# A change to a kernel

A Trainium2 kernel in raw Bass. Each change is traced through the code before it is run; then its result is given, and at the end why.

## The inputs

From the reference program:

~~~python
kernel_name = 'mk_early_fusion_d1_tok_img768_r4_623f56'
~~~

The reference program's inputs, by name, type and shape:

~~~text
x: float32 [32, 3, 112, 112]
txt: float32 [32, 32, 192]
L0_tok_pl_w: float32 [192, 3, 16, 16]
L0_tok_pl_b: float32 [192]
L0_tok_pl_dw: float32 [192, 1, 3, 3]
L0_tok_pl_pw: float32 [192, 192, 1, 1]
L0_tok_pl_pwb: float32 [192]
L0_tok_pg_w1: float32 [192, 768, 1, 1]
L0_tok_pg_b1: float32 [192]
L0_tok_pg_dw: float32 [192, 1, 3, 3]
L0_tok_pg_pw: float32 [192, 192, 1, 1]
L0_tok_pg_pwb: float32 [192]
L0_tok_pg_w2: float32 [192, 192, 1, 1]
L0_tok_pg_b2: float32 [192]
L0_tok_alpha: float32 [1, 192, 1, 1]
L0_tok_f1_dw: float32 [192, 1, 3, 3]
L0_tok_f1_pw: float32 [192, 192, 1, 1]
L0_tok_f1_pwb: float32 [192]
L0_tok_f2_dw: float32 [192, 1, 3, 3]
L0_tok_f2_pw: float32 [192, 192, 1, 1]
L0_tok_f2_pwb: float32 [192]
L0_tok_f3_dw: float32 [192, 1, 3, 3]
L0_tok_f3_pw: float32 [192, 192, 1, 1]
L0_tok_f3_pwb: float32 [192]
L0_tok_ln_g: float32 [192]
L0_tok_ln_b: float32 [192]
L0_tok_cls: float32 [1, 1, 192]
L0_attn_w_norm1: float32 [192]
L0_attn_W_in: float32 [384, 192]
L0_attn_W_gate: float32 [384, 192]
L0_attn_W_xproj: float32 [128, 384]
L0_attn_W_dt: float32 [384, 96]
L0_attn_b_dt: float32 [384]
L0_attn_A_log: float32 [384, 16]
L0_attn_D_skip: float32 [384]
L0_attn_W_out: float32 [192, 384]
L0_attn_w_ffn_norm: float32 [192]
L0_attn_W_up: float32 [512, 192]
L0_attn_W_gate_ffn: float32 [512, 192]
L0_attn_W_down: float32 [192, 512]
L0_ffn_ln1_g: float32 [192]
L0_ffn_ln1_b: float32 [192]
L0_ffn_in_proj_w: float32 [576, 192]
L0_ffn_in_proj_b: float32 [576]
L0_ffn_out_proj_w: float32 [192, 192]
L0_ffn_out_proj_b: float32 [192]
L0_ffn_ln2_g: float32 [192]
L0_ffn_ln2_b: float32 [192]
L0_ffn_router_w: float32 [8, 192]
L0_ffn_router_b: float32 [8]
L0_ffn_w1: float32 [8, 192, 768]
L0_ffn_b1: float32 [8, 768]
L0_ffn_w2: float32 [8, 768, 192]
L0_ffn_b2: float32 [8, 192]
~~~

## The kernel

This version passes the check below. Parts that the changes do not touch are left out, as marked.

~~~python
import itertools
from contextlib import ExitStack
import numpy as np
import concourse.bass as bass
from concourse import mybir
F32 = mybir.dt.float32
BF16 = mybir.dt.bfloat16
I32 = mybir.dt.int32
ALU = mybir.AluOpType
ACT = mybir.ActivationFunctionType
AX = mybir.AxisListType
B = 32
D = 192
HD = D // 2
# ... lines 15 to 17 left out
S = 1 + PATCHES + TXT
# ... lines 19 to 22 left out
class Own:
    def __init__(self, eng, sem, base=0):
        self.eng, self.sem, self.base, self.n = eng, sem, base, 0
# ... lines 26 to 29 left out
    def need(self, n):
        self.eng.wait_ge(self.sem, self.base + n)
class Stage:
    pass
def stack(base, *tensors):
    at = {}
    for name, size in tensors:
        at[name] = base
        base += -(-size // 32) * 32
    return at, base
# ... lines 40 to 63 left out
V_N = 129
CH = 4
IM = B // CH
NP = IM * PATCHES
# ... lines 68 to 78 left out
def tokenizer(nc, ctx, at, ps, H, vec, ident, eye, xcol, w_pl, w_pg, had, pw_mix, w96, vecs, pwb_row, lng_row, lnb_row, cls_row, txt):
    if True:
        def sb(name, shape, dt=F32):
            return nc.alloc_sbuf_tensor_at(name, shape, dt, offset=at[name])
        sems = []
        def sem(name):
            sems.append(ctx.enter_context(nc.semaphore(name)))
            return sems[-1]
# ... lines 87 to 98 left out
        L2 = sb("L2", [HD, 2, CH, NP])
# ... lines 100 to 104 left out
        TWO, PAIRS = ROW * GRID + PATCHES, IM // 2
        T0 = P1[0:TWO].rearrange("p k n -> p (k n)")[:, 0:CH * PAIRS * D].rearrange("p (b c) -> p b c", b=CH * PAIRS)
        rows = sb("rows", [TWO, 3, D])
# ... lines 108 to 144 left out
        def dw(eng, own, src, dst, tiles, c, col, done, given=None, read=None, tap=tap, parts=TAP_PARTS):
            part = src.shape[0]
            for k in tiles:
                if given is not None:
                    eng.wait_ge(*given(k))
                for t in range(9):
                    if t == 8 and read is not None:
                        eng.wait_ge(*read(k))
                    w = vec[0:part, col + 9 * k + t:col + 9 * k + t + 1]
                    for a, b in parts:
                        cols = slice(a * GRID, b * GRID)
                        acc = flat(psF[0:part, cols])
# ... lines 157 to 160 left out
                        else:
                            i = eng.scalar_tensor_tensor(flat(dst[:, k, cols]) if t == 8 else acc, tap(src, k, c, t, a, b), w, acc,
# ... lines 163 to 165 left out
            eng.sem_inc(done, 1)
# ... lines 167 to 195 left out
        def tensor(pe, tail):
# ... lines 197 to 233 left out
            for w in range(WAVES):
# ... lines 235 to 279 left out
                if w == WAVES - 2:
                    pe.wait_ge(s_r1, CH)
                    tail("first gates")
# ... lines 283 to 298 left out
        def scalar(act, tail):
# ... lines 300 to 303 left out
            for k, row in enumerate((pwb_row, lng_row, lnb_row)):
                act.dma_start(rows[:, k, :], row.rearrange("(a c) -> a c", a=1).broadcast_to([TWO, D])).then_inc(s_rows, 16)
# ... lines 306 to 347 left out
            for w in range(WAVES):
# ... lines 349 to 363 left out
                if w < CH:
# ... lines 365 to 368 left out
                    for k in range(2):
                        act.activation(L2[:, k, w, :], psA[0:HD, k, 0:NP], ACT.Identity,
# ... lines 371 to 403 left out
                if w == WAVES - 2:
                    tail("first gates")
                if w == CH - 2:
                    diagonals()
        def vector(v, tail):
# ... lines 409 to 416 left out
            def take_rows(c):
                for n in range(c * FILLS, (c + 1) * FILLS):
                    v.wait_ge(s_f[2], n + 1)
                    v.tensor_tensor(T0[:, 2 * n:2 * n + 2, :], f3_bank[n % 2].rearrange("p (j c) -> p j c", j=2),
                                    rows[:, 0:1, :].broadcast_to([TWO, 2, D]), ALU.add).then_inc(s_t0, 1)
# ... lines 422 to 428 left out
                for b in range(c * PAIRS, (c + 1) * PAIRS):
                    i = own.did(v.scalar_tensor_tensor(T0[:, b, :], T0[:, b, :], mv[:, b, 0:1], rows[:, 1, :], ALU.subtract, ALU.mult))
                own.need(i)
            def norm_rows(c):
                v.wait_ge(s_rs, c + 1)
                for b in range(c * PAIRS, (c + 1) * PAIRS):
                    i = v.scalar_tensor_tensor(T0[:, b, :], T0[:, b, :], rs[:, b:b + 1], rows[:, 2, :], ALU.mult, ALU.add)
# ... lines 436 to 473 left out
            tail("last rows")
            norm_rows(CH - 1)
        def gpsimd(g, tail):
            own = Own(g, s_ownp)
            def roots(c):
                g.wait_ge(s_mv, (c + 1) * PAIRS)
                a = slice(c * PAIRS, (c + 1) * PAIRS)
# ... lines 481 to 498 left out
            for w in range(WAVES):
# ... lines 500 to 514 left out
                if 0 <= w - 2 < CH:
                    c = w - 2
                    g.wait_ge(s_r2, c + 1)
                    for k in range(2):
                        i = g.tensor_tensor(by_images(PF[2], k, c), L2[:, k, c, :].rearrange("p (r i c) -> p r i c", i=IM, r=GRID),
# ... lines 520 to 528 left out
G = 4
N = G * S
ROUNDS = B // G
INNER = 384
NI = INNER // 128
STATE = 16
FFN = 512
NF = FFN // 128
EXPERTS = 8
TILES = B * S * 2 // 128 + EXPERTS - 1
RW = 208
CAP = -(-B * S // 128) * 128
BUCKET_ROWS = EXPERTS * CAP + 8 * 128
def at_least(eng, sem, value):
    if not isinstance(value, int) or value > 0:
        eng.wait_ge(sem, value)
HEADS = 12
DH = 16
DFF = 768
KF = DFF // 128
# ... lines 549 to 551 left out
def attention_front(nc, ctx, at, ps, H, vec, ident, w_qk, w_v, w_ao, w_r, rows_c, cst):
    def sb(name, shape, dt=F32):
        return nc.alloc_sbuf_tensor_at(name, shape, dt, offset=at[name])
    def sem(name):
        return ctx.enter_context(nc.semaphore(name))
# ... lines 557 to 560 left out
    kB = sb("kB", [128, 2, 3, G, 4, S]); V = sb("V", [S, 2, G, HEADS, DH + 1]); XS = sb("XS", [S, 2, G, RW]); inc = sb("c_inc", [S, EXPERTS, G + 1])
# ... lines 562 to 568 left out
    def loads(sp):
        for dst, src in ((wqk, w_qk), (wv, w_v), (wao, w_ao), (wr, w_r), (cs, cst)):
            sp.dma_start(dst[:], src).then_inc(s_w, 16)
        sp.dma_start(bro[:], rows_c.rearrange("(a n) -> a n", a=1).broadcast_to([S, 2 * D + EXPERTS])).then_inc(s_w, 16)
# ... lines 573 to 604 left out
    def project(pe, name, m_, done):
        for k in range(2):
            mm = pe.matmul(ps[:, BANKS[name], 0:N], wqk[:, k, m_, :], x2T[:, k, :], start=k == 0, stop=k == 1)
        mm.then_inc(done, 1)
# ... lines 609 to 628 left out
    def keep_keys(act, j, par, m_, place):
        act.wait_ge(s_k, j * 3 + (m_ + 1))
        for h in range(4):
            c = slice(32 * h, 32 * h + 32)
# ... lines 633 to 652 left out
def mamba(nc, ctx, block, at, ps, tok, fr, H, vec, ident, w_zg, w_x, w_dt, a_log, w_o, w_ug, w_dn, bc_d, xs):
    if True:
        def sb(name, shape, dt=F32):
            return nc.alloc_sbuf_tensor_at(name, shape, dt, offset=at[name])
        def sem(name):
            return ctx.enter_context(nc.semaphore(name))
        mv = sb("b_mv", [S, B, 2]); root = sb("b_root", [S, 2, B]); nb = sb("b_nb", [S, 2, B]); negm = sb("b_negm", [S, B])
        st = sb("b_st", [S, IM, 6]); r1, r12, nb1, nb12 = root[:, 0, :], root[:, 1, :], nb[:, 0, :], nb[:, 1, :]
        wzg = sb("wzg", [128, 3, INNER]); wx = sb("wx", [128, NI, 128]); wdt = sb("wdt", [HD, INNER])
        wo = sb("wo", [128, NI, D]); wug = sb("wug", [128, 3, FFN]); wdn = sb("wdn", [128, NF, D])
        A = sb("A", [128, NI, STATE])
        zero = sb("b_zero", [128, RW])
        s_w = sem("b_w"); s_wA = sem("b_wA"); s_wo = sem("b_wo"); s_wug = sem("b_wug"); s_cst = sem("b_cst"); s_zero = sem("b_zs"); s_zf = sem("b_zf")
# ... lines 666 to 671 stand in the diff
        sg = sb("sg", [128, 2, N]); z = sb("z", [128, 2, NI * N]); dtin = sb("dtin", [HD, N])
# ... lines 673 to 679 stand in the diff
        ss = sb("b_ss", [S, G]); ms = sb("b_ms", [S, G]); rr = sb("b_rr", [S, G])
        SIDE, SIDE0, BANK_A, BANK_S, BANK_Y = 2, 6, 0, 2, 4
        HALF = NI * N // 2
        s_A = sem("b_A"); s_A2 = sem("b_A2"); s_r1 = sem("b_r1s")
        s_hn = sem("b_hn"); s_tr = sem("b_tr"); s_hT = sem("b_hT"); s_gt = sem("b_gt"); s_zi = sem("b_zi")
        s_sg = sem("b_sg"); s_z = sem("b_z"); s_xp = sem("b_xp"); s_dtin = sem("b_dtin")
# ... lines 686 to 692 stand in the diff
        hs = ps[:, BANK_S:BANK_S + 2, :].rearrange("p a b -> p (a b)")[:, 0:NI * N]
        PIECES = ((0, 0, 0, N), (0, 1, N, HALF), (1, 1, HALF, 2 * N), (1, 2, 2 * N, 3 * N))
        def f2(t):
            return t.rearrange("p a b -> p (a b)")
        SIDE_TILES = [("O0", 0, s_x1, 2, 1), ("O1", 0, s_x1, 2, 2), ("RT0", 1, s_hT, 2, 1), ("RT1", 1, s_hT, 2, 2),
                      ("RG0", 1, s_z, 3, 1), ("RI0", 1, s_z, 3, 1), ("RG1", 1, s_z, 3, 2), ("RI1", 1, s_z, 3, 2),
                      ("RG2", 1, s_z, 3, 3), ("RI2", 1, s_z, 3, 3), ("X", 1, s_dtin, 1, 1),
                      ("PT0", 0, s_hfT, 2, 1), ("PT1", 0, s_hfT, 2, 2), ("D0", 1, s_xd, 3, 1), ("D1", 1, s_xd, 3, 2),
                      ("D2", 1, s_xd, 3, 3), ("G0", 0, s_av, 4, 1), ("U0", 0, s_av, 4, 1),
                      ("G1", 0, s_av, 4, 2), ("U1", 0, s_av, 4, 2), ("G2", 0, s_av, 4, 3), ("U2", 0, s_av, 4, 3),
# ... lines 703 to 707 left out
        WIDE.update(N0=BANK_Y, N1=BANK_Y + 1)
# ... lines 709 to 712 left out
        def program(engine, scan_first, step, pre, post, ending, side_first=False, done=(), late=lambda: None):
# ... lines 714 to 722 left out
            for s in range(STATE):
                if s not in done:
# ... lines 725 to 728 left out
            late()
# ... lines 730 to 735 left out
                turn(last, 1, s, True, True, False)
            ending(last)
        @block.sync
        def _(sp):
            def tail(point):
                if point == "stages over":
                    for dst, src in ((wzg, w_zg), (wx, w_x), (wdt, w_dt)):
                        sp.dma_start(dst[:], src).then_inc(s_w, 16)
                if point == "last sums":
# ... lines 745 to 750 stand in the diff
                sp.wait_ge(s_BCs, j + 1)
                if j >= 2:
                    sp.wait_ge(s_bx, (j - 1) * STATE)
# ... lines 754 to 763 stand in the diff
                    sp.wait_ge(s_zero, 1)
# ... lines 765 to 777 stand in the diff
            def free(name, mine, other):
                n = PLACE[name]
                side = SIDE_TILES[n][1]
                for back in range(1, len(SIDE_TILES) // SIDE + 1):
                    k = n - SIDE * back
                    _, kind, s_free, per, at = SIDE_TILES[k]
                    index = mine if kind == side else other
                    if index is None:
                        continue
                    if k < 0:
# ... lines 788 to 791 left out
            def turn(src, names, done, mine, other):
                for k in range(2):
# ... lines 794 to 796 left out
                    mm.then_inc(done, 1)
            def pair(banks, w, x, m, done):
                c_ = slice(m * 128, (m + 1) * 128)
                for k in range(2):
                    pe.matmul(ps[:, banks[k], 0:N], w[:, k, c_], x[:, 0, :], start=True, stop=False)
                for k in range(2):
                    half = slice(64 * k, 64 * k + 64)
                    pe.matmul(ps[:, banks[k], 0:N], w[half, 2, c_], x[half, 1, :], start=False, stop=True).then_inc(done[k], 1)
            def step_size(name, m, j, other):
                free(name, j, other)
                pe.matmul(ps[:, bank(name), 0:N], wdt[:, m * 128:(m + 1) * 128], dtin[:], start=True, stop=True).then_inc(s_dtp, 1)
            def pre(j, par, s, other):
                if s == 2:
                    pe.wait_ge(s_hn, j + 1)
                    turn(hn, ("RT0", "RT1"), s_tr, j, other)
                if s in (3, 4, 5):
# ... lines 813 to 817 left out
                    pair((bank(f"RG{m}"), bank(f"RI{m}")), wzg, hT, m, (s_gt, s_zi))
                if s == 6:
                    pe.wait_ge(s_z, j * 3 + 3)
                    free("X", j, other)
                    for k in range(NI):
                        mm = pe.matmul(ps[:, bank("X"), 0:N], wx[:, k, :], z[:, par, k * N:(k + 1) * N],
                                       start=k == 0, stop=k == NI - 1)
# ... lines 825 to 831 left out
            def post(p, par, s, other):
                if s == 1:
                    pe.wait_ge(s_y, p + 1)
                    for h in range(2):
                        free(f"O{h}", p, other)
                        for q in range(2):
                            c = (2 * h + q) * S
                            for k in range(NI):
                                mm = pe.matmul(ps[0:S, bank(f"O{h}"), q * D:(q + 1) * D], y[:, k * N + c:k * N + c + S], wo[:, k, :],
                                               start=k == 0, stop=k == NI - 1)
# ... lines 842 to 859 left out
                        if not is_last(p):
                            free(f"N{h}", p, other)
                        for q in range(2):
                            c = (2 * h + q) * S
                            for k in range(NF):
                                mm = pe.matmul(ps[0:S, wide(f"N{h}", p), q * D:(q + 1) * D], av[:, k, c:c + S], wdn[:, k, :],
                                               start=k == 0, stop=k == NF - 1)
                        mm.then_inc(s_dn, 1)
            def first():
                pe.wait_ge(tok.s_t0, CH * IM // 4)
# ... lines 870 to 883 stand in the diff
                mm.then_inc(s_ys, 1)
            def step(i, par, s, last):
                add_y(i, par, s)
            def late():
                pe.wait_ge(s_wo, 32)
                pe.wait_ge(s_wug, 16)
            EARLY = (2, 3, 4)
            def tail(point):
                for s in {"first gates": (2, 3), "second gates": (4,)}[point]:
                    pre(0, 0, s, None)
# ... lines 894 to 918 left out
            program(pe, first, step, pre, post, ending, side_first=True, done=EARLY, late=late)
        @block.scalar
        def _(act):
            def keep_turned(dst, names, v_, done, kept, j):
                high = slice(64, 128)
                act.wait_ge(done, j * 2 + 1)
                act.activation(dst[:, 0, :], ps[:, bank(names[0]), 0:N], ACT.Identity, bias=0.0, scale=vec[:, v_:v_ + 1]).then_inc(kept, 1)
                act.wait_ge(done, j * 2 + 2)
                for rows in (high, slice(0, 64)):
                    a = act.activation(dst[rows, 1, :], ps[high, bank(names[1]), 0:N], ACT.Identity, bias=0.0, scale=vec[high, v_ + 1:v_ + 2])
# ... lines 929 to 932 left out
            def softplus_in(j, m):
                act.wait_ge(s_dtp, j * 3 + (m + 1))
                act.activation(rl[:, m, :], ps[:, bank(f"D{m}"), 0:N], ACT.Relu, bias=vec[:, V_B_DT + m:V_B_DT + m + 1])
                act.activation(ax[:, m, :], ps[:, bank(f"D{m}"), 0:N], ACT.Abs, bias=vec[:, V_B_DT + m:V_B_DT + m + 1]).then_inc(s_xd, 1)
            def logarithm(j):
                act.wait_ge(s_u, j + 1)
                act.activation(f2(lnw[:]), f2(u[:]), ACT.Ln, bias=1.0).then_inc(s_c1, 1)
            def pre(j, par, s, other):
                if s == 1:
                    if isinstance(j, int) and j == 0:
                        act.wait_ge(s_r1, 1)
                    for q in range(G):
                        h_, b = rows_of(j, q)
                        a = act.activation(hn[:, q, :], h_, ACT.Identity, bias=nb12[:, b], scale=r12[:, b])
                    a.then_inc(s_hn, 1)
                if s == 2:
                    keep_turned(hT, ("RT0", "RT1"), V_H_NORM, s_tr, s_hT, j)
                if s in (3, 4, 5):
# ... lines 951 to 954 left out
                    act.activation(sg[:, m % 2, :], ps[:, bank(f"RG{m}"), 0:N], ACT.Tanh, scale=0.5).then_inc(s_sg, 1)
                if s == 6:
                    act.wait_ge(s_xp, j + 1)
                    at_least(act, s_bd, j * 16)
                    act.activation(BCs[:], ps[96:96 + 2 * STATE, bank("X"), 0:N], ACT.Copy).then_inc(s_BCs, 1)
                    act.activation(dtin[:], ps[0:HD, bank("X"), 0:N], ACT.Copy).then_inc(s_dtin, 1)
# ... lines 961 to 963 left out
                if s == 9:
                    softplus_in(j, 2)
                    act.wait_ge(s_xd, j * 3 + 3)
                    act.activation(f2(u[:]), f2(ax[:]), ACT.Exp, scale=-1.0).then_inc(s_u, 1)
# ... lines 968 to 997 left out
            def decays(i, par, t):
                for h, parts in ((0, ((0, 0, G, 0), (1, 0, G // 2, N))), (1, ((1, G // 2, G, 0), (2, 0, G, N // 2)))):
                    at_least(act, s_scan, 2 * (i * STATE + t) + (h - 1))
# ... lines 1001 to 1007 left out
                    a.then_inc(s_ab, 1)
            def first():
# ... lines 1010 to 1018 left out
            def drain(p):
                act.wait_ge(s_ys, p * STATE + STATE)
                act.activation(y[:].rearrange("p (a n) -> p a n", a=2), ps[:, BANK_Y:BANK_Y + 2, 0:HALF], ACT.Copy).then_inc(s_y, 1)
            def step(i, par, s, last):
# ... lines 1023 to 1026 left out
                if s == 3 and isinstance(i, int) and i == 0:
                    act.wait_ge(s_bx, 1)
                    for m in range(NI):
                        a = act.activation(skip[:, m, :], ident[:], ACT.Copy, scale=vec[:, V_DSKIP + m:V_DSKIP + m + 1])
                    a.then_inc(s_skip, 1)
            def late():
                act.wait_ge(s_r1, CH)
            def tail(point):
                for s in {"first gates": (1, 2, 3), "second gates": (4,)}[point]:
# ... lines 1036 to 1054 left out
            program(act, first, step, pre, post, ending, side_first=True, done=(1, 2, 3, 4), late=late)
        @block.vector
        def _(v):
# ... lines 1058 to 1060 left out
            def chunk_stats(c):
                a = slice(c * IM, (c + 1) * IM)
# ... lines 1063 to 1074 left out
            def pre(j, par, s, other):
                if s in (3, 4, 5):
# ... lines 1077 to 1079 left out
                    v.scalar_tensor_tensor(z[:, par, m * N:(m + 1) * N], sg[:, m % 2, :], 1.0, ps[:, bank(f"RI{m}"), 0:N],
                                           ALU.add, ALU.mult).then_inc(s_z, 1)
                if s == 10 and isinstance(j, int) and j == 0:
                    v.wait_ge(s_u, 1)
                    v.tensor_scalar(f2(ax[:]), f2(u[:]), 1.0, -1.0, ALU.add, ALU.add).then_inc(s_w1, 1)
                    v.wait_ge(s_w1, 1)
                    v.tensor_tensor(f2(ax[:]), f2(u[:]), f2(ax[:]), ALU.subtract).then_inc(s_sp, 1)
                    v.wait_ge(s_sp, 1)
                    v.tensor_tensor(f2(ax[:]), f2(ax[:]), f2(rl[:]), ALU.add).then_inc(s_sp, 1)
# ... lines 1089 to 1091 left out
                    v.tensor_tensor(f2(dt[:, par]), f2(ax[:]), f2(lnw[:]), ALU.add).then_inc(s_dt, 1)
# ... lines 1093 to 1107 left out
                    v.scalar_tensor_tensor(av[:, m, :], th[:, m % 2, :], 0.5, ps[:, wide(f"U{m}", p), 0:N], ALU.mult, ALU.mult).then_inc(s_av, 1)
                if s in (14, 15):
                    h = s - 14
                    if h == 0:
                        v.wait_ge(s_add, p + 1)
                    v.wait_ge(s_dn, p * 2 + (h + 1))
                    v.tensor_tensor(H[:, bass.ds(p * G + 2 * h, 2), :], x1[:, 2 * h:2 * h + 2, :],
                                    ps[0:S, wide(f"N{h}", p), 0:2 * D].rearrange("p (j c) -> p j c", j=2), ALU.add).then_inc(s_H, 1)
            def scan(i, t):
                for h in range(2):
# ... lines 1118 to 1124 stand in the diff
            def first():
                v.sem_inc(s_left, 1)
                scan(0, 0)
# ... lines 1128 to 1136 stand in the diff
                if point == "last but one taps":
                    v.wait_ge(tok.s_cls, 32)
                    chunk_stats(0)
                    v.wait_ge(s_w, 48)
                    v.tensor_scalar(wzg[:, 1, :], wzg[:, 1, :], 0.5, None, ALU.mult)
                    v.tensor_scalar(wzg[64:128, 2, :], wzg[64:128, 2, :], 0.5, None, ALU.mult).then_inc(s_cst, 1)
                if point == "last wave":
                    v.wait_ge(tok.s_lr, CH - 1)
                    pre(0, 0, 3, None)
                if point == "last taps":
                    pre(0, 0, 4, None)
                if point == "last rows":
# ... lines 1149 to 1180 left out
            program(v, first, step, pre, post, ending, done=(3, 4, 5, 6))
        @block.gpsimd
        def _(g):
            def chunk_roots(c):
                a = slice(c * IM, (c + 1) * IM)
# ... lines 1186 to 1188 left out
                g.tensor_tensor(nb[:, :, a], root[:, :, a], negm[:, a].rearrange("p (a b) -> p a b", a=1).broadcast_to([S, 2, IM]),
                                ALU.mult).then_inc(s_r1, 1)
            def pre(j, par, s, other):
                if s in (10, 11) and isinstance(j, int) and j == 0:
                    return
                if s == 10:
                    g.tensor_scalar(f2(ax[:]), f2(u[:]), 1.0, -1.0, ALU.add, ALU.add).then_inc(s_w1, 1)
                    g.wait_ge(s_w1, j + 1)
                    g.tensor_tensor(f2(ax[:]), f2(u[:]), f2(ax[:]), ALU.subtract).then_inc(s_sp, 1)
                    g.wait_ge(s_sp, j * 2 + 1)
                    g.tensor_tensor(f2(ax[:]), f2(ax[:]), f2(rl[:]), ALU.add).then_inc(s_sp, 1)
                if s == 11:
                    g.wait_ge(s_c1, j + 1)
                    g.wait_ge(s_sp, j * 2 + 2)
                    g.tensor_tensor(f2(dt[:, par]), f2(ax[:]), f2(lnw[:]), ALU.add).then_inc(s_dt, 1)
                    g.wait_ge(s_dt, j + 1)
                    g.tensor_tensor(f2(dtz[:, par]), f2(dt[:, par]), z[:, par, :], ALU.mult).then_inc(s_dtz, 1)
            def post(p, par, s, other):
                if s == 4:
                    g.wait_ge(s_ms, p + 1)
                    g.tensor_tensor(rr[:], ms[:], nh[:, 0, 0:G], ALU.pow).then_inc(s_rr, 1)
                if s == 6:
                    g.wait_ge(s_hf, p + 1)
                    for k in range(2):
                        n = g.tensor_tensor(x1[:, 2 * k:2 * k + 2, :], x1[:, 2 * k:2 * k + 2, :],
                                            H[:, bass.ds(p * G + 2 * k, 2), :], ALU.add)
# ... lines 1215 to 1221 stand in the diff
                p = (par + t // STATE) % 2
                g.tensor_tensor(Bx[:, t % RING], dtz[:, p],
                                BC[:, t % STATE // GROUP, 0, t % GROUP, :].rearrange("p (a n) -> p a n", a=1).broadcast_to([128, NI, N]),
                                ALU.mult).then_inc(s_bx, 1)
            def first():
                g.wait_ge(tok.s_tapped, CH)
                g.wait_ge(tok.s_dwf[2], CH)
                g.sem_inc(s_left, 1)
                for t in range(AHEAD):
# ... lines 1231 to 1233 left out
                    g.wait_ge(s_u, i + 2)
                if not last or s + AHEAD < STATE:
                    inputs(i, par, s + AHEAD)
            def tail(point):
                chunk_roots(0)
            g.memset(nh[:], -0.5).then_inc(s_nh, 1)
            g.wait_ge(s_nh, 1)
            tok.gpsimd(g, tail)
            for c in range(1, CH):
# ... lines 1243 to 1248 stand in the diff
                post(last, 1, 4, None)
                post(last, 1, 6, None)
                fr.roots(g, 1)
                fr.roots(g, 2)
            program(g, first, step, pre, post, ending)
        left = Stage()
        left.s_H, left.s_add = s_H, s_add
        return left
K_NORM, K_PICK, K_RANK, K_GATES, K_PLACE = 8, 7, 13, 6, 4
FIRST = 12
HANDED = 7
FULL_ROUNDS = 4
assert (FULL_ROUNDS * G * S * 2 - EXPERTS * 127) // 128 >= FIRST
def attention(nc, ctx, block, at, ps, fr, left, H, out, xs, W1, W2, te, to, ident, vec, w1d, w2d, b1d, b2d):
    if True:
        def sb(name, shape, dt=F32):
            return nc.alloc_sbuf_tensor_at(name, shape, dt, offset=at[name])
        def sem(name):
            return ctx.enter_context(nc.semaphore(name))
# ... lines 1268 to 1284 left out
        le_rest = sb("c_le2", [1, TILES + 1 - FIRST, EXPERTS]); XS_more = [sb("XS3", [S, G, RW]), sb("XS2", [S, G, RW])]
# ... lines 1286 to 1299 left out
        ex = experts(nc, ctx, at, ps, out, W1, W2, te, to, ident, vec, xs, s_s, s_tab, s_b2)
# ... lines 1301 to 1330 left out
        def _(sp):
# ... lines 1332 to 1342 left out
            sp.dma_start(ex.b2[:], b2d.rearrange("(a e) d -> a e d", a=1).broadcast_to([128, EXPERTS, D])).then_inc(s_b2, 16)
# ... lines 1344 to 1356 left out
            for done in s_late:
                sp.wait_ge(done, 16 * 2 * G)
# ... lines 1359 to 1362 left out
        def _(pe):
# ... lines 1364 to 1375 left out
            def turn(src, names, done, i):
                for k in range(2):
# ... lines 1378 to 1381 left out
                    mm.then_inc(done, 1)
            def project(name, m_, done, j):
# ... lines 1384 to 1386 left out
                mm.then_inc(done, 1)
# ... lines 1388 to 1428 left out
            def step(i, par, q):
                g = i * G + q
                if behind(i, q, 0):
# ... lines 1432 to 1434 left out
                    at_least(pe, s_E, g)
# ... lines 1436 to 1443 left out
                if behind(i, q, 2):
# ... lines 1445 to 1450 left out
                    at_least(pe, s_x3, i * G + (q - 3))
# ... lines 1452 to 1570 left out
        def _(v):
# ... lines 1572 to 1577 left out
            def step(i, par, q):
                if behind(i, q, 0):
# ... lines 1580 to 1583 left out
                    at_least(v, s_pt, i * G + (q - 1))
                    for a in range(2):
                        n = v.tensor_tensor(E[:, q % 2, 6 * a:6 * a + 6, :], sc[:, a],
                                            mx[:, q % 2, 6 * a:6 * a + 6].rearrange("p (h a) -> p h a", a=1).broadcast_to([S, 6, S]),
                                            ALU.subtract)
                    n.then_inc(s_E, 1)
                if behind(i, q, 2):
# ... lines 1591 to 1595 left out
                    v.tensor_tensor(ao[:, c % 2], o[:, :, 0:DH], rc[:, c % 2].rearrange("p (h a) -> p h a", a=1).broadcast_to([S, HEADS, DH]),
# ... lines 1597 to 1609 left out
                if behind(i, q, 3):
# ... lines 1611 to 1613 left out
                    if c == 0:
                        at_least(v, s_add, r - 1)
# ... lines 1616 to 1638 left out
            def norm(p, par, q):
                if q == 3:
# ... lines 1641 to 1651 left out
                    assert n == K_NORM, n
            ie = iota_e.rearrange("p (a e) -> p a e", a=1).broadcast_to(W)
            def col(a):
                return a.rearrange("p (b a) -> p b a", a=1).broadcast_to(W)
# ... lines 1656 to 1666 left out
            def pick(p):
# ... lines 1668 to 1671 left out
                v.tensor_tensor(L[:], ps[0:S, bank("LG"), 0:G * EXPERTS].rearrange("p (b e) -> p b e", b=G),
                                bro[:, 2 * D:].rearrange("p (a e) -> p a e", a=1).broadcast_to(W), ALU.add).then_inc(s_L, 1)
# ... lines 1674 to 1682 left out
                assert own.n == K_PICK, own.n
            def rank(p):
# ... lines 1685 to 1697 left out
                assert own.n == K_RANK - K_GATES, own.n
            def gates(p):
# ... lines 1700 to 1709 left out
                assert own.n == K_GATES, own.n
            def offsets(p):
# ... lines 1712 to 1714 left out
                v.tensor_tensor(sl[:], ps[0:S, bank("PX"), 0:G * EXPERTS].rearrange("p (e q) -> p q e", q=G),
                                first_row.rearrange("p (a e) -> p a e", a=1).broadcast_to(W), ALU.add).then_inc(s_sl, 1)
            def place(p):
# ... lines 1718 to 1725 left out
                assert n == K_PLACE, n
# ... lines 1727 to 1734 left out
            def which_experts(first, number, le):
                TW = [1, number, EXPERTS]
                do(v.tensor_tensor(le[:], ct[:].rearrange("p (a e) -> p a e", a=1).broadcast_to(TW),
                                   iota_t[0:1, 0:number].rearrange("p (t a) -> p t a", a=1).broadcast_to(TW), ALU.is_le))
                do(v.tensor_reduce(tf[:, 0:number], le[:], AX.X, ALU.add))
                own.did(v.tensor_scalar(te[:, first:first + number], tf[:, 0:number], float(EXPERTS - 1), None, ALU.min))
                do(v.tensor_tensor(le[:], le[:], hop[:].rearrange("p (a e) -> p a e", a=1).broadcast_to(TW), ALU.mult))
            def which_rows(first, number, le, starts):
# ... lines 1743 to 1746 left out
                do(v.tensor_copy(to[:, first:first + number], tf[:, 0:number]))
# ... lines 1748 to 1802 left out
        def _(g):
            g.wait_ge(s_w, 16 * 6)
            g.wait_ge(s_r1, 3)
            def scatter(p, c, ks=(0, 1)):
                for k in ks:
                    g.indirect_dma_start(out=xs, out_offset=bass.IndirectOffsetOnAxis(ap=slot[:, p % 2, k, c:c + 1], axis=0),
# ... lines 1809 to 1861 left out
            t.done()
def experts(nc, ctx, at, ps, out, W1, W2, te, to, ident, vec, xs, s_s, s_tab, s_b2):
    if True:
        def sb(name, shape, dt=F32):
            return nc.alloc_sbuf_tensor_at(name, shape, dt, offset=at[name])
        def sem(name):
            return ctx.enter_context(nc.semaphore(name))
        xg = sb("xg", [128, 2, RW]); xT = sb("xT", [128, 2, 2, 128]); b1 = sb("e_b1", [128, KF, EXPERTS]); wh = sb("wh", [128, 4, DFF // 2]); hb = sb("hb", [128, 2, DFF])
        hT = sb("hT_", [128, 2, KF, 128]); yb = sb("yb", [128, 2, D]); yt = sb("yt", [128, 4, D]); b2 = sb("b2", [128, EXPERTS, D])
# ... lines 1871 to 1874 left out
        s_ht = sem("e_ht"); s_hT = sem("e_hT"); s_y = sem("e_y"); s_yb = sem("e_yb"); s_yt = sem("e_yt"); s_add = sem("e_add")
# ... lines 1876 to 1879 left out
        def rest_of(engine, step, first):
            for j in range(first, FIRST + 4):
# ... lines 1882 to 1891 left out
        def loads(sp):
            t = Stage()
            def load(j, p):
                row = sp.value_load(to[0:1, bass.ds(j, 1)] if not isinstance(j, int) else to[0:1, j:j + 1],
                                    min_val=0, max_val=BUCKET_ROWS - 128)
                sp.dma_start(xg[:, p, :], xs[bass.ds(row, 128), :]).then_inc(s_xg[p], 16)
# ... lines 1898 to 1909 left out
        def tensor(pe):
# ... lines 1911 to 1914 left out
            def turn(j, p):
                pe.wait_ge(s_xg[p], per_slot(j, p))
                if not isinstance(j, int) or j >= 3:
                    at_least(pe, s_xT, j)
# ... lines 1919 to 1921 left out
            def up(j, p4, e):
# ... lines 1923 to 1925 left out
                at_least(pe, s_ge, j)
# ... lines 1927 to 1929 left out
                for h in range(2):
                    half = slice(64 * h, 64 * h + 64)
# ... lines 1932 to 1934 left out
            def flip(j, p):
                pe.wait_ge(s_ge, j + 1)
                at_least(pe, s_hT, j)
# ... lines 1938 to 1940 left out
            def down(j, p, e, between):
                pe.wait_ge(s_hT, j + 1)
                at_least(pe, s_yb, j)
                for k in range(KF):
                    if k == 1:
                        between()
                    mm = pe.matmul(ps[:, Y, 0:D], hT[:, p, k, :], W2[:, k, bass.ds(e, 1), :].rearrange("p a n -> p (a n)"),
                                   start=k == 0, stop=k == KF - 1)
                mm.then_inc(s_y, 1)
# ... lines 1950 to 1967 left out
        def scalar(act):
            t = Stage()
            def affine(j, p):
                act.wait_ge(s_tx, j + 1)
                high = slice(64, 128)
                act.activation(xT[:, p, 0, :], ps[:, turned(j), 0:128], ACT.Identity, bias=vec[:, V_E_B:V_E_B + 1], scale=vec[:, V_E_G:V_E_G + 1])
                for rows in (high, slice(0, 64)):
                    a = act.activation(xT[rows, p, 1, :], ps[high, turned(j), 128:256], ACT.Identity,
# ... lines 1976 to 1983 left out
            def hidden(j, p):
# ... lines 1985 to 1991 left out
                for k in range(KF):
                    a = act.activation(hT[:, p, k, :], ps[:, FLIPPED + k // 3, (k % 3) * 128:(k % 3 + 1) * 128], ACT.Gelu,
# ... lines 1994 to 2006 left out
        def vector(v):
# ... lines 2008 to 2018 left out
            def affine(j, p):
                v.wait_ge(s_tx, j + 1)
                high = slice(64, 128)
                v.tensor_scalar(xT[:, p, 0, :], ps[:, turned(j), 0:128], vec[:, V_E_G:V_E_G + 1], vec[:, V_E_B:V_E_B + 1], ALU.mult, ALU.add)
                for rows in (high, slice(0, 64)):
                    a = v.tensor_scalar(xT[rows, p, 1, :], ps[high, turned(j), 128:256], vec[high, V_E_G + 1:V_E_G + 2],
                                        vec[high, V_E_B + 1:V_E_B + 2], ALU.mult, ALU.add)
                a.then_inc(s_xT, 1)
            def step(j, p4):
# ... lines 2028 to 2040 left out
                if is_tile(j - 1):
                    n = (p4 + 3) % 4
                    v.wait_ge(s_y, j)
# ... lines 2044 to 2055 left out
        def gpsimd(g):
# ... lines 2057 to 2064 left out
            def done():
# ... lines 2066 to 2069 left out
            t.add, t.done, t.high_rows = add, done, high_rows
# ... lines 2071 to 2080 left out
def _two_thirds(a):
    import numpy as np
    a = np.asarray(a).reshape(192)
    return np.stack([a[0:128], np.concatenate([a[128:192], a[128:192]])], axis=1)
def _paired(first, second):
    import numpy as np
    first, second = np.asarray(first).T, np.asarray(second).T
    return np.stack([first[0:128], second[0:128], np.concatenate([first[128:192], second[128:192]])], axis=1)
def _mixed(loc, g):
    import numpy as np
    loc, g = np.asarray(loc).reshape(192, -1), np.asarray(g).reshape(192, -1)
    return np.stack([loc[0:128], np.concatenate([loc[128:192], g[128:192]]), g[0:128]], axis=1)
# ... lines 2093 to 2108 left out
def _layout(x):
# ... lines 2110 to 2118 left out
    a["w96"] = np.stack([t[n].reshape(192, 192).T.reshape(2, 96, 192)
# ... lines 2120 to 2130 left out
    a["cls_row"] = np.broadcast_to(t["tok_cls"].reshape(1, 192), (32, 192))
    a["txt"] = t["txt"]
    rows = lambda w, p: w.T.reshape(-1, p, w.shape[0]).transpose(1, 0, 2)
    a["w_zg"] = _paired(t["attn_W_gate"], t["attn_W_in"])
    wx = t["attn_W_xproj"]
    a["w_x"] = rows(wx, 128)
    a["w_dt"] = t["attn_W_dt"].T
    a["a_log"] = t["attn_A_log"].reshape(3, 128, 16).transpose(1, 0, 2)
    a["w_o"] = rows(t["attn_W_out"], 128)
    a["w_ug"] = _paired(t["attn_W_gate_ffn"], t["attn_W_up"])
    a["w_dn"] = rows(t["attn_W_down"], 128)
    a["eye"] = np.eye(128, dtype=f32)
    wq, wk, wv = t["ffn_in_proj_w"].reshape(3, 192, 192)
    a["w_qk"] = rows(np.concatenate([_heads(wq), _heads(wk)]), 96).reshape(96, 2, 6, 128)
    a["w_v"], a["w_ao"], a["w_r"] = rows(wv, 96), rows(t["ffn_out_proj_w"], 96), rows(t["ffn_router_w"], 96)
# ... lines 2146 to 2152 left out
    before = np.triu(np.ones((s, s), f32), 1)
    keep = np.ones((8, 5), f32)
    keep[:, 0] = 0
    wide = lambda v: np.broadcast_to(v.reshape(1, -1), (s, v.size))
    token = 128 + np.arange(32)[None, :] * s + np.arange(s)[:, None]
    a["cst"] = np.concatenate([before, np.ones((s, s), f32), wide(np.arange(8, dtype=f32)), wide(np.arange(8, dtype=f32) * CAP),
                               wide(keep), token.astype(f32), wide(np.arange(49, dtype=f32))], axis=1)
    return {k: np.ascontiguousarray(v) for k, v in a.items()}
def places(base):
    F, NS = 4, 3 * N * 4
    shared, base = stack(-(-base // 32) * 32, ("vec", V_N * F), ("b_id", 128 * F), ("te", (TILES + 1) * F),
                         ("to", (TILES + 1) * F))
    pad, half = PADN * F, NP * 2 * F
    dense = 2 * IM * ROW * GRID * F
    early, over = stack(base, ("wp", 6 * D * F), ("hd", 2 * PIX * F), ("wc", KT * 2 * D * F), ("pwm", 3 * D * F), ("xc", 2 * KT * NP * F),
                        ("D1", 3 * NP * F), ("LS", half), ("G2", half), ("TG", half), ("PF0", 2 * pad), ("PF1", 2 * pad))
# ... lines 2169 to 2181 stand in the diff
    rest, top = stack(late["prod"], ("dt", 2 * NS), ("dtz", 2 * NS), ("xl", 2 * G * D * F))
    assert top <= late["DF0"]
    states, top = stack(top, ("hc", 4 * NS))
    assert top <= late["rows"]
    post, top = stack(top, ("y", NS), ("x1", G * D * F), ("hf", G * D * F), ("hfT", 2 * N * F), ("th", 2 * N * F), ("av", NF * N * F),
                      ("wug", 4 * FFN * F), ("b_zero", RW * F), ("b_ss", G * F), ("b_ms", G * F), ("b_rr", G * F))
    assert top <= end
    stats, _ = stack(end, ("b_st", IM * 6 * F), ("b_mv", B * 2 * F), ("b_root", 2 * B * F), ("b_nb", 2 * B * F), ("b_negm", B * F),
                     ("b_nh", 2 * IM * F))
    small = G * F
    table = G * EXPERTS * F
    front, top = stack(base, ("wqk", 12 * 128 * F), ("wv", 2 * D * F), ("wao", 2 * D * F), ("wr", 2 * EXPERTS * F),
                       ("bro", (2 * D + EXPERTS) * F), ("c_cst", (2 * S + 2 * EXPERTS + EXPERTS * (G + 1) + B + TILES + 1) * F), ("qb", 3 * F),
                       ("c_turned", G * D * F), ("x2T", 2 * N * F), ("qT", 2 * NS), ("V", 2 * G * HEADS * (DH + 1) * F),
                       ("c_mv", 2 * B * F), ("c_root", 2 * B * F), ("c_stats", 6 * B * F), ("c_nh", 2 * B * F))
    assert top <= first["BC"]
    routing, top = stack(top, ("c_x", 2 * D * F), ("ao", 2 * D * F), ("aoT", 4 * S * F), ("XN", 2 * G * D * F),
                         *((name, table) for name in ("c_L", "c_eq", "c_t", "c_l2", "c_sel0", "c_sel1", "c_gt0", "c_gt1", "c_sl")),
                         *((name, small) for name in ("c_ms", "c_rr", "c_m0", "c_m1", "c_it", "c_d", "c_e2", "c_gs0", "c_gs1")),
                         ("c_st", G * 6 * F), ("c_mg", G * 2 * F), ("c_sf", 2 * G * F), ("c_slot", 4 * G * F), ("c_ni", EXPERTS * F),
                         ("c_nt", EXPERTS * F), ("c_ct", EXPERTS * F), ("c_hop", EXPERTS * F), ("c_tf", (TILES + 1) * F),
# ... lines 2203 to 2209 stand in the diff
                       ("tail", 4 * (EXPERTS + 1) * F), ("dest", 4 * F))
    assert top <= heads["kB"] + 12 * N * F
    tiles2, top = stack(heads["kB"] + 12 * N * F, ("hb", 2 * DFF * F), ("hT_", 2 * KF * 128 * F), ("XS2", G * RW * F))
    assert top <= heads["XS"]
    table_, top = stack(front["wqk"], ("XS3", G * RW * F), ("c_le2", (TILES + 1 - FIRST) * EXPERTS * F))
    assert top <= front["wv"]
    table1, top = stack(front["c_stats"], ("c_le1", FIRST * EXPERTS * F), ("c_fl", EXPERTS * F), ("c_t1", EXPERTS * F))
    assert top <= front["c_nh"]
    at = {}
    for part in (shared, early, late, first, scan, more, rest, states, post, stats, front, routing, heads, heads2, w_experts, tiles, tiles2, table_, table1):
        at.update(part)
    return at
def program(nc, io):
    xs = nc.dram_tensor("buckets", (BUCKET_ROWS, RW), F32, kind="Internal").ap()
    bc_d = nc.dram_tensor("bc_rows", (2, 2 * STATE, N), F32, kind="Internal").ap()
    with nc.sbuf_tensor("H", [S, B, D], F32) as H:
        with ExitStack() as ctx, ExitStack() as tok_ctx:
# ... lines 2227 to 2234 left out
            left = mamba(nc, ctx, block, at, ps, tok, fr, H, vec, ident, io["w_zg"], io["w_x"], io["w_dt"], io["a_log"], io["w_o"],
                         io["w_ug"], io["w_dn"], bc_d, xs)
# ... lines 2237 to 2241 left out
            attention(nc, ctx, block, at, ps, fr, left, H, io["out"], xs, W1, W2, te, to, ident, vec, io["w1d"], io["w2d"], io["b1d"], io["b2d"])
# ... lines 2243 to 2253 left out
~~~

## The check

Each version is built for the chip and then run in the instruction-level simulator with its race detector on. The run must end, and the outputs must be finite and agree with the reference within bounds. A version can fail by a data race, a semaphore race, a deadlock, NaN or inf, wrong values, a read of memory that it has not written, or a refusal by the build. The simulator fills memory that was never written with NaN and refuses most reads of bytes that still belong to an earlier tile. The race detector takes semaphore waits and drains, with what follows from them, as order. Queue order serves between TensorE's matmuls and transposes, except in the row-tile case below; on another engine it does not order a compute instruction's write after an earlier compute instruction's read, whatever the distance. It also counts as data races, when nothing orders them, two engines on one PSUM bank and 32-partition quadrant, reads included; two matmuls from different row tiles of one tiling mode into one bank and quadrant; and two Pool instructions in which different Q7 cores both read or both write the same 16 partitions, the cores being counted from each operand's start partition. A wait on an engine's compute instruction covers its earlier compute instructions. Most reads of SBUF or PSUM bytes last written under another tensor's name are refused, padding included.

## Change 1, to the kernel above

~~~diff
--- before.py
+++ after.py
@@ -666,6 +666,8 @@
         s_own = sem("b_own"); s_left = sem("b_left"); s_var = sem("b_var"); s_root = sem("b_roots"); s_nh = sem("b_nhs"); nh = sb("b_nh", [S, 2, IM])
         RING = 4
         GROUP = 4
+        PARTS = (1, 1, 2, 2)
+        SKIP = 9
         LONG = 4
         AHEAD = 3
         xl = sb("xl", [S, 2, G, D]); hn = sb("hn", [S, G, D]); hT = sb("hT", [128, 2, N])
@@ -673,7 +675,7 @@
         BCs = sb("BCs", [2 * STATE, N])
         rl = sb("rl", [128, NI, N]); ax = sb("ax", [128, NI, N]); u = sb("u", [128, NI, N]); lnw = sb("lnw", [128, NI, N])
         dt = sb("dt", [128, 2, NI, N]); dtz = sb("dtz", [128, 2, NI, N])
-        BC = sb("BC", [128, STATE // GROUP, 2, GROUP, N]); Bx = sb("Bx", [128, RING, NI, N])
+        BC = sb("BC", [128, STATE // GROUP, 2, GROUP, N]); CL = sb("CL", [128, GROUP, N]); Bx = sb("Bx", [128, RING, NI, N])
         hc = sb("hc", [128, LONG, NI, N]); skip = sb("skip", [128, NI, 128])
         y = sb("y", [128, NI * N]); x1 = sb("x1", [S, G, D]); hf = sb("hf", [S, G, D]); hfT = sb("hfT", [128, 2, N])
         th = sb("th", [128, 2, N]); av = sb("av", [128, NF, N])
@@ -686,7 +688,7 @@
         s_BCs = sem("b_BCs"); s_bd = sem("b_bd"); s_BC = [sem(f"b_BC{g}") for g in range(STATE // GROUP)]
         s_dtp = sem("b_dtp"); s_xd = sem("b_xd"); s_u = sem("b_u")
         s_w1 = sem("b_w1"); s_c1 = sem("b_c1"); s_sp = sem("b_sp"); s_dt = sem("b_dt"); s_dtz = sem("b_dtz")
-        s_ab = sem("b_ab"); s_bx = sem("b_bx"); s_scan = sem("b_scan"); s_hc = sem("b_hc"); s_ys = sem("b_ys"); s_skip = sem("b_skip"); s_y = sem("b_y")
+        s_ab = sem("b_ab"); s_bx = sem("b_bx"); s_scan = sem("b_scan"); s_hc = sem("b_hc"); s_hm = sem("b_hm"); s_ys = sem("b_ys"); s_skip = sem("b_skip"); s_y = sem("b_y")
         s_o = sem("b_o"); s_x1 = sem("b_x1"); s_sq = sem("b_sqs"); s_ms = sem("b_mss"); s_rr = sem("b_rr2"); s_hf = sem("b_hf"); s_tr2 = sem("b_tr2")
         s_hfT = sem("b_hfT"); s_g = sem("b_g"); s_up = sem("b_up"); s_th = sem("b_th"); s_tv = sem("b_tv"); s_av = sem("b_av"); s_dn = sem("b_dn")
         s_H = sem("b_H"); s_xl = sem("b_xl"); s_add = sem("b_add")
@@ -745,6 +747,10 @@
                     sp.dma_start(A[:], a_log).then_inc(s_wA, 16)
                     for dst, src in ((wo, w_o), (wdn, w_dn)):
                         sp.dma_start(dst[:], src).then_inc(s_wo, 16)
+            def fill(j):
+                part = BUCKET_ROWS // ROUNDS
+                sp.dma_start(xs[j * part:(j + 1) * part, :].rearrange("(n p) c -> p n c", p=128),
+                             zero[:].rearrange("p (a c) -> p a c", a=1).broadcast_to([128, part // 128, RW])).then_inc(s_zf, 16)
             tok.sync(sp, tail)
             for j in range(ROUNDS):
                 par = j % 2
@@ -754,10 +760,31 @@
                 sp.dma_start(bc_d[par], BCs[:]).then_inc(s_bd, 16)
                 sp.wait_ge(s_bd, 16 * (j + 1))
                 rows = bc_d[par].rearrange("(a k g s) n -> a g k s n", a=1, k=2, s=GROUP)
-                for g in range(STATE // GROUP):
-                    if j >= 1:
-                        sp.wait_ge(s_hc, (j - 1) * STATE + (g + 1) * GROUP)
-                    sp.dma_start(BC[:, g], rows[:, g].broadcast_to([128, 2, GROUP, N])).then_inc(s_BC[g], 16)
+                def spread(g, k=slice(0, 2)):
+                    dst = BC[:, g, k]
+                    if k == slice(1, 2) and g == 3 and par == 1:
+                        dst = CL[:].rearrange("p (k s) n -> p k s n", k=1)
+                    sp.dma_start(dst, rows[:, g, k].broadcast_to([128, k.stop - k.start, GROUP, N])).then_inc(s_BC[g], 16)
+                old = (j - 1) * STATE
+                if j >= 1:
+                    sp.wait_ge(s_hc, old + 4)
+                spread(0)
+                if j >= 2:
+                    sp.wait_ge(s_hc, old)
+                spread(3, slice(1, 2))
+                if j >= 1:
+                    fill(j)
+                    sp.wait_ge(s_hc, old + 8)
+                spread(1)
+                if j >= 1:
+                    sp.wait_ge(s_bx, old + 12)
+                spread(2, slice(0, 1))
+                if j >= 1:
+                    sp.wait_ge(s_bx, old + 16)
+                spread(3, slice(0, 1))
+                if j >= 1:
+                    sp.wait_ge(s_hc, old + 12)
+                spread(2, slice(1, 2))
                 if j == 0:
                     sp.wait_ge(tok.s_out[CH - 1], 32)
                     sp.dma_start(wug[:], w_ug).then_inc(s_wug, 16)
@@ -765,13 +792,11 @@
                     sp.wait_ge(s_left, 4)
                     for s_ in tok.sems:
                         sp.sem_clear(s_)
-                part = BUCKET_ROWS // ROUNDS
-                sp.dma_start(xs[j * part:(j + 1) * part, :].rearrange("(n p) c -> p n c", p=128),
-                             zero[:].rearrange("p (a c) -> p a c", a=1).broadcast_to([128, part // 128, RW])).then_inc(s_zf, 16)
+                    fill(0)
             sp.wait_ge(s_dt, ROUNDS)
             fr.loads(sp)
             for g in range(STATE // GROUP):
-                sp.wait_ge(s_BC[g], 16 * ROUNDS)
+                sp.wait_ge(s_BC[g], 16 * PARTS[g] * ROUNDS)
             sp.wait_ge(s_zf, 16 * ROUNDS)
         @block.tensor
         def _(pe):
@@ -870,14 +895,14 @@
                 pe.sem_inc(s_left, 1)
                 pe.wait_ge(s_cst, 2)
             def add_y(i, par, s):
-                pe.wait_ge(s_hc, i * STATE + (s + 1))
-                if s == 0:
-                    at_least(pe, s_y, i)
-                if s == STATE - 1:
+                if s == SKIP:
                     if isinstance(i, int) and i == 0:
                         pe.wait_ge(s_skip, 1)
                     for h, m, a, b in PIECES:
                         pe.matmul(ps[:, BANK_Y + h, a - h * HALF:b - h * HALF], skip[:, m, :], z[:, par, a:b], start=False, stop=False)
+                pe.wait_ge(s_hc, i * STATE + (s + 1))
+                if s == 0:
+                    at_least(pe, s_y, i)
                 for h in range(2):
                     mm = pe.matmul(ps[:, BANK_Y + h, 0:HALF], ident[:], f2(hc[:, s % LONG])[:, h * HALF:(h + 1) * HALF],
                                    start=s == 0, stop=s == STATE - 1)
@@ -1118,7 +1143,7 @@
                     v.wait_ge(s_ab, 2 * (i * STATE + t) + (h + 1))
                     if h == 0:
                         v.wait_ge(s_bx, i * STATE + (t + 1))
-                        at_least(v, s_hc, i * STATE + t)
+                    at_least(v, s_hc if h else s_hm, i * STATE + t)
                     c = slice(h * HALF, (h + 1) * HALF)
                     v.tensor_tensor_scan(hs[:, c], ps[:, BANK_A + h, 0:HALF], f2(Bx[:, t % RING])[:, c],
                                          0.0, ALU.mult, ALU.add).then_inc(s_scan, 1)
@@ -1128,9 +1153,10 @@
             def step(i, par, s, last):
                 v.wait_ge(s_scan, 2 * (i * STATE + s) + 2)
                 at_least(v, s_ys, i * STATE + (s - LONG + 1))
-                v.tensor_tensor(hc[:, s % LONG], hs.rearrange("p (a n) -> p a n", a=NI),
-                                BC[:, s // GROUP, 1, s % GROUP, :].rearrange("p (a n) -> p a n", a=1).broadcast_to([128, NI, N]),
-                                ALU.mult).then_inc(s_hc, 1)
+                C = CL[:, s % GROUP, :] if par == 1 and s // GROUP == 3 else BC[:, s // GROUP, 1, s % GROUP, :]
+                for a, b, done in ((0, 2, s_hm), (2, 3, s_hc)):
+                    v.tensor_tensor(hc[:, s % LONG, a:b], hs.rearrange("p (a n) -> p a n", a=NI)[:, a:b],
+                                    C.rearrange("p (a n) -> p a n", a=1).broadcast_to([128, b - a, N]), ALU.mult).then_inc(done, 1)
                 if not last or s + 1 < STATE:
                     scan(i, s + 1)
             def tail(point):
@@ -1215,7 +1241,7 @@
                     n.then_inc(s_add, 1)
             def inputs(i, par, t):
                 if t % GROUP == 0:
-                    g.wait_ge(s_BC[t % STATE // GROUP], (i + t // STATE + 1) * 16)
+                    g.wait_ge(s_BC[t % STATE // GROUP], (i + t // STATE + 1) * 16 * PARTS[t % STATE // GROUP])
                 at_least(g, s_scan, 2 * (i * STATE + (t - RING + 1)))
                 if t % STATE == 0:
                     g.wait_ge(s_dtz, i + t // STATE + 1)
@@ -1243,6 +1269,7 @@
                 chunk_roots(c)
             g.memset(zero[:], 0.0).then_inc(s_zero, 1)
             def ending(last):
+                g.wait_ge(s_ys, (ROUNDS - 1) * STATE + SKIP + 1)
                 g.wait_ge(s_bx, ROUNDS * STATE)
                 fr.fills(g, lambda: g.wait_ge(s_hc, ROUNDS * STATE))
                 fr.roots(g, 0)
@@ -2169,13 +2196,13 @@
     late, end = stack(over, ("PF2", 2 * pad), ("L2", CH * half), ("R2", half), ("prod", PRODUCTS * NP * F), ("DF0", dense),
                       ("DF1", dense), ("DF2", dense), ("wf", 8 * D * F), ("rows", 3 * D * F), ("gate", 8 * F), ("st", IM * 6 * F),
                       ("mv", B * 2 * F), ("ve", B * F), ("rs", B * F), ("nh", B * F), ("P1", 3 * pad))
-    first, top = stack(base, ("rl", NS), ("ax", NS), ("u", NS), ("lnw", NS), ("hn", G * D * F), ("hT", 2 * N * F), ("sg", 2 * N * F), ("skip", NI * 128 * F),
-                       ("dtin", N * F), ("BCs", N * F), ("room", N * F + 4096), ("wzg", 4 * INNER * F), ("wx", NI * 128 * F + 544), ("wdt", INNER * F),
+    first, top = stack(base, ("rl", NS), ("ax", NS), ("u", NS), ("lnw", NS), ("hn", G * D * F), ("hT", 2 * N * F), ("sg", 2 * N * F),
+                       ("dtin", N * F), ("BCs", N * F), ("skip", NI * 128 * F), ("wzg", 4 * INNER * F), ("wx", NI * 128 * F + 544), ("wdt", INNER * F),
                        ("BC", 2 * STATE * N * F))
     first["diag"] = -(-first["dtin"] // 64) * 64
     assert early["xc"] <= first["diag"] and first["diag"] + 9 * HD * F <= first["wzg"] and first["wzg"] <= early["D1"]
     assert top <= late["L2"] and first["BC"] < early["PF0"]
-    scan, top = stack(top, ("Bx", 4 * NS))
+    scan, top = stack(top, ("Bx", 4 * NS), ("CL", 4 * N * F))
     assert top <= late["L2"]
     more, top = stack(late["L2"], ("z", 2 * NS), ("A", NI * STATE * F), ("wo", NI * D * F), ("wdn", NF * D * F))
     assert top <= late["prod"]
@@ -2203,7 +2230,7 @@
                          ("mx", 2 * HEADS * F), ("rc", 2 * HEADS * F), ("Mx", EXPERTS * (G + 1) * F))
     top = max(top, first["BC"])
     heads, top = stack(top, ("c_inc", EXPERTS * (G + 1) * F), ("kB", 24 * N * F), ("XS", 2 * G * RW * F))
-    assert top <= scan["Bx"]
+    assert top <= late["L2"]
     heads2, top = stack(top, ("E", 2 * HEADS * S * F), ("PT", 2 * HEADS * S * F))
     w_experts, end = stack(top, ("W1", EXPERTS * W1_ROW * F), ("wh", 2 * DFF * F), ("W2", KF * EXPERTS * D * F))
     tiles, top = stack(heads["kB"], ("xg", 2 * RW * F), ("xT", 4 * 128 * F), ("e_b1", KF * EXPERTS * F), ("yb", 2 * D * F), ("yt", 4 * D * F), ("b2", EXPERTS * D * F),
~~~

### Trace

**Step 1. The diff, hunk by hunk.**
- Constants `PARTS = (1, 1, 2, 2)` and `SKIP = 9`.
- New SBUF tensor `CL` [128, 4, N].
- New semaphore `s_hm`.
- Sync: `fill(j)` is factored out. The `BC` loads become six `spread` calls per round. Groups 2 and 3 get their B part (k=0) and C part (k=1) in separate DMAs. C of group 3 goes to `CL` in odd rounds.
- Sync end: waits are scaled by `PARTS`, and the fill moves.
- PE `add_y`: the skip matmuls move from s=15 to s=9, ahead of the `s_hc` wait.
- Vector `scan`: h=0 waits `s_hm`, h=1 waits `s_hc`.
- Vector `step`: the product is split 0:2 (`s_hm`) and 2:3 (`s_hc`), with C taken from `CL` or `BC`.
- Pool `inputs`: the wait is scaled by `PARTS`. Pool `ending` gains a wait on `s_ys`.
- Layout: `skip` moves behind `BCs`, `room` goes, `CL` follows `Bx`, and one assert is relaxed to `late["L2"]`.

**Step 2. Sizes.** `cst` has `arange(49)` for TILES+1, so TILES=48 and S is 82 or 83. With S=82, N=328, NS=3936 and HALF=492. BUCKET_ROWS = 8·2688+1024 = 22528, and 22528/8 = 2816 = 22·128, so `fill` divides evenly.

**Step 3. Shapes of the new DMAs.** `rows[:, g, k]` with a slice is [1, 1 or 2, 4, N], broadcast to [128, ...]. `CL` rearranged with k=1 is [128, 1, 4, N]. Both sides agree.

**Step 4. Vector split.** Does scan half 0 overwrite unread `hs`? It writes columns 0:492. The product over a=0:2 reads 0:656 and increments `s_hm`, and h=0 waits `s_hm` ≥ 16i+t. Half 1 writes 492:984 after `s_hc`, which the later product increments and which covers the earlier one. Each semaphore rises once per step, so the counts fit. Slot reuse of `hc` still waits `s_ys`. This is closed.

**Step 5. PE skip matmuls.** They run at s=9 with start=False, between start at s=0 and stop at s=15, on the same `BANK_Y` banks. The first_mm of s=0 cleared and then set the bits, so they add. In round 0, `s_skip` comes from ScalarE step 3, where the block that writes `skip` itself waits only for `s_bx` ≥ 1, and PE needs it only at s=9, so no cycle shows. `z[:, par]` is read earlier than before, which only shortens its life.

**Step 6. Data under the spreads.** For round j, old=16(j-1).
- Group 0 goes after `s_hc` ≥ old+4, group 1 after old+8. Both parts are consumed by then.
- B of group 2 goes after `s_bx` ≥ old+12, and B of group 3 after old+16. Pool has read them.
- C of group 2 goes after `s_hc` ≥ old+12.
- C of group 3 alternates between `BC` and `CL`. Its last reader was round j-2, covered by `s_hc` ≥ old. The bytes are safe.
- `bc_d[par]` is rewritten after `s_bx` ≥ 16(j-1), behind Pool's waits on every part of round j-2.

**Step 7. Deadlock.** `s_bx` = old+16 is reached at Pool step 12 of round j-1. Pool needs group 0 of round j only at step 13, and that load was issued earlier. Group 2 C needs `s_hc` old+12, well before its use. No cycle appears.

**Step 8. Layout.** Offsets are from the base.
- `dtin` is at 24064, `BCs` at 25376, `skip` at 26688, `wzg` at 28224, `BC` at 37984, `Bx` at 79968 and `CL` at 95712, ending at 100960. The old end was 101120, so `top <= late["L2"]` is easier.
- `diag` needs 3456 bytes from at most 63 past `dtin`, and `wzg` is 4160 past it. That fits.
- `front` sums to 33728 ≤ 37984.
- `early["xc"] <= first["diag"]` depends on KT and PIX, which are left out.

**Step 9. New overlaps.** `V` (25664 to 32192) now covers `skip` and part of `wzg`. Pool's fills wait `s_ys` ≥ 112+10, which follows the skip matmuls of round 7 and the older `wzg` reads on PE. `diag` reaches `skip`, but `skip` is written after ScalarE has waited `s_xp`, which covers the tokenizer matmuls on PE. `CL` is first written in round 1, after Sync waited `s_left` ≥ 4. `XS` may reach `Bx`. The fills' callback waits for the final `s_hc`, but which writes follow it is left out.

**Step 10. Counts on `s_BC[3]`.** Each round adds 32: C_j first, then B_j. Pool waits at t=12: `g.wait_ge(s_BC[...], (i + ... + 1) * 16 * 2)`, which is 32(j+1). With AHEAD=3 this wait stands at step 9 of compute round j. Can a DMA of round j+1 add to the semaphore before that wait?

For C_{j+1}, Sync passes these waits: `s_BCs` ≥ j+2, `s_bx` ≥ 16j (for j ≥ 1), its own `s_bd`, `s_hc` ≥ 16j+4, and `s_hc` ≥ 16j. `BCs` of round j+1 is made by ScalarE's `pre` at s=6, from `z` made at s=3 to 5. None of these implies Pool's t=12 wait, and `s_hc` ≥ 16j+4 implies inputs only through t=3.

**Step 11. Numbers.** At j=0, C_0 and B_0 give 32, and Pool's wait for 32 is at step 9. C_1 may be issued after `s_hc` ≥ 4. No one has waited for B_0 by then. With C_0 landed (16), 16 increments from C_1 can meet the wait for 32 while B_0 is unfinished. The Trainium skill (DMA page) says completion is not FIFO per issuing engine, and that two in-flight DMAs sharing one semaphore can satisfy a wait early. The middle trip j=3 is the same: the target is 128, C_3 brings 112, and B_3 and C_4 compete for the last 16. Round 7 has no successor.

**Step 12. Does another chain order B_j before C_{j+1}?** The old loop waited `s_hc` ≥ 16j+16 before the group 3 reload, behind Pool's wait. Now the only consumer wait on `s_BC[3]` before the end is Pool's at t=12. In time, B_j starts several steps earlier and probably lands first, so values would likely be right, but no wait states that order.

**Step 13. The other groups.** Group 2: B_{j+1} follows `s_bx` ≥ 16j+12, behind Pool's t=8 wait. Group 0 follows `s_hc` ≥ 16j+4 and group 1 follows 16j+8, both behind their waits. `s_zf` is only waited at its total. Only group 3 is open.

**Step 14. Weighing.** Data placement and counts hold. The fault is that the early C part of group 3 shares `s_BC[3]` with a B part nobody has yet awaited, so different increments can meet Pool's wait. It arises from round 1's loads on. A semaphore race report is the forecast. The doubt is whether the detector reports it when B_j lands long before.

Verdict before the run: it fails with a semaphore race (chance of passing: 36 in 100).

### Result

The version passed the check. It also gave the right result on a Trainium2 chip.

## Why change 1 passed

A near version failed with a data race:

~~~text
RaceCondition: Single-core race (core 0)
READ(skip_129) without proper synchronization with prior op WRITE(V_91) which is Pool instruction #292, but this READ is only synchronized with Pool instructions through #290.
Prior Instruction I-6096 :  PL Memset out=[dt.float32@V_91_set:[[1632, 82], [1, 1632]]] mode=Const constant=1065353216  update:S[c_cst]++1
Current Instruction I-1398 :  PE Matmult wait:S[b_hc]>=128 out=[dt.float32@ps_set+2048:[[4096, 128], [1, 328]]] in=[dt.float32@z_116_set+984:[[1968, 128], [1, 328]], dt.float32@skip_129_set:[[384, 128], [1, 128]]] start_tensor_calc=False stop_tensor_calc=False tile_size=(128, 128) tile_position=(0, 0) 
~~~

From that version to this one:

~~~diff
--- before.py
+++ after.py
@@ -668,4 +668,5 @@
         GROUP = 4
         PARTS = (1, 1, 2, 2)
+        SKIP = 9
         LONG = 4
         AHEAD = 3
@@ -895,12 +896,12 @@
                 pe.wait_ge(s_cst, 2)
             def add_y(i, par, s):
-                pe.wait_ge(s_hc, i * STATE + (s + 1))
-                if s == 0:
-                    at_least(pe, s_y, i)
-                if s == STATE - 1:
+                if s == SKIP:
                     if isinstance(i, int) and i == 0:
                         pe.wait_ge(s_skip, 1)
                     for h, m, a, b in PIECES:
                         pe.matmul(ps[:, BANK_Y + h, a - h * HALF:b - h * HALF], skip[:, m, :], z[:, par, a:b], start=False, stop=False)
+                pe.wait_ge(s_hc, i * STATE + (s + 1))
+                if s == 0:
+                    at_least(pe, s_y, i)
                 for h in range(2):
                     mm = pe.matmul(ps[:, BANK_Y + h, 0:HALF], ident[:], f2(hc[:, s % LONG])[:, h * HALF:(h + 1) * HALF],
@@ -1269,4 +1270,5 @@
             g.memset(zero[:], 0.0).then_inc(s_zero, 1)
             def ending(last):
+                g.wait_ge(s_ys, (ROUNDS - 1) * STATE + SKIP + 1)
                 g.wait_ge(s_bx, ROUNDS * STATE)
                 fr.fills(g, lambda: g.wait_ge(s_hc, ROUNDS * STATE))
~~~

The change moves `skip` to bytes 26688 to 28224 past the base, under `V` (25664 to 32192). In the near version the skip matmuls ran at s = 15, behind `wait:S[b_hc]>=128`, and nothing held Pool's `V` memset until they had read. The message names that pair: `READ(skip_129)` against `WRITE(V_91)`, Pool #292, with the read ordered only through #290.

Here the matmuls run at `SKIP = 9`, and Pool's `ending` first waits `s_ys` for 7·16+9+1 = 122. That increment sits on a later matmul of the same step, and the Trainium skill (TensorE page) says matmuls complete in program order. Before the change `skip` ended at 25600, below `V`, so placement protected it.

The shared `s_BC[3]` holds too. Before C of round j+1, Sync issues `sp.dma_start(bc_d[par], BCs[:])` behind B of round j and waits for all 16(j+2) of `s_bd`. The Trainium skill (DMA page) says each engine's increment lands only after its earlier writes. Both copies use 16 engines by its divisor rule (32 and 128 rows), so B of round j has landed. That the detector credits this same order is likely, not shown.

The trace in hindsight. Step 12 went wrong: "no wait states that order". Step 10 had listed "its own `s_bd`" among Sync's waits and dropped it, looking only for a chain through Pool's t = 12 wait. What matters is whether B of round j can still be in flight when C of round j+1 is issued. The printed lines `sp.dma_start(bc_d[par], BCs[:]).then_inc(s_bd, 16)` and `sp.wait_ge(s_bd, 16 * (j + 1))` lie between the two on one queue. The strongly ordered increment on all 16 engines closes it.

Step 11 cited the warning that completion is not FIFO per issuing engine. The page's example is a later copy on one engine, which is not this shape. Its "16 increments from C_1 can meet the wait for 32 while B_0 is unfinished" is therefore false, as are step 13's "Only group 3 is open" and step 14's fault. Step 9 did close the `V` over `skip` overlap correctly, with the same 122.

To carry over. When several DMAs share one semaphore, check whether an intervening DMA on the same queue, using all the same engines and waited to its full count, already forces the earlier one to land. When a layout move puts a tensor under a later one, check that the later writer waits for the last read.
